# A change to a kernel

A Trainium2 kernel in raw Bass. Each change is traced through the code before it is run; then its result is given, and at the end why.

## The inputs

The reference program's inputs, by name, type and shape:

~~~text
x: float32 [4, 512, 512]
ctx_1024: float32 [4, 512, 256]
L0_xattn_in_proj_w: float32 [512, 256]
L0_xattn_conv_w: float32 [512, 4]
L0_xattn_conv_b: float32 [512]
L0_xattn_x_proj_w: float32 [48, 512]
L0_xattn_dt_proj_w: float32 [512, 16]
L0_xattn_dt_proj_b: float32 [512]
L0_xattn_A_log: float32 [512, 16]
L0_xattn_D: float32 [512]
L0_ffn_wa: float32 [512, 16]
L0_ffn_rg: float32 [16, 512, 256]
L0_ffn_rgb: float32 [16, 256]
L0_ffn_rw1: float32 [16, 512, 256]
L0_ffn_rb1: float32 [16, 256]
L0_ffn_rw2: float32 [16, 256, 512]
L0_ffn_rb2: float32 [16, 512]
L0_ffn_sg: float32 [2, 512, 256]
L0_ffn_sgb: float32 [2, 256]
L0_ffn_sw1: float32 [2, 512, 256]
L0_ffn_sb1: float32 [2, 256]
L0_ffn_sw2: float32 [2, 256, 512]
L0_ffn_sb2: float32 [2, 512]
~~~

## The kernel

This version passes the check below. Parts that the changes do not touch are left out, as marked.

~~~python
from contextlib import ExitStack
import concourse.bass as bass
from concourse import mybir
F32 = mybir.dt.float32
F32R = mybir.dt.float32r
I32 = mybir.dt.int32
U32 = mybir.dt.uint32
ALU = mybir.AluOpType
ACT = mybir.ActivationFunctionType
AX_X = mybir.AxisListType.X
P = 128
BANK = 512
B, L, D = 4, 512, 512
DM, DI, DS, DR, DC = 256, 512, 16, 16, 4
E, SH, F, TOPK = 16, 2, 256, 2
T = B * L
NT = T // P
LT = L // P
EC = DI // P
KC = D // P
MC = DM // P
FC = F // P
STEPS = B * DS
# ... lines 24 to 28 left out
XD = DR + 2 * DS
EPS = 1e-5
def kernel_body(nc, x, ctx_t, in_proj_t, conv_w, conv_b, x_proj_t, dt_proj_t, dt_b,
# ... lines 32 to 35 left out
    with ExitStack() as ctx:
        def sb(name, shape, dt=F32):
            return ctx.enter_context(nc.sbuf_tensor(name, shape, dt))
        def sem(name):
            return ctx.enter_context(nc.semaphore(name))
        ps = ctx.enter_context(nc.psum_tensor("ps", [P, 8, BANK], F32))
        r0 = sb("r0", [P, 10240])
        with ExitStack() as first:
            mem = first.enter_context(nc.sbuf_tensor("mem", [P, 3 * EC * T], F32))
            acc = first.enter_context(nc.sbuf_tensor("acc", [P, NT, DI], F32))
        split = sb("split", [P, 3 * EC * T])
        acc_again = sb("acc_again", [P, NT * DI])
        ru, rd, rt = (mem[:, i * EC * T:(i + 1) * EC * T] for i in range(3))
        split_u, split_d, split_t = (split[:, i * EC * T:(i + 1) * EC * T] for i in range(3))
        def view(region, start, *shape):
            n = 1
            for s in shape:
                n *= s
            v = region[:, start:start + n]
            if len(shape) == 2:
                v = v.rearrange("p (a b) -> p a b", b=shape[1])
            if len(shape) == 3:
                v = v.rearrange("p (a b c) -> p a b c", b=shape[1], c=shape[2])
            return v
# ... lines 60 to 69 stand in the diff
        one_e = view(r0, 4096, 2, EC, L)
        PROJ_BANK = DT_BANK = (0, 1, 4, 5)
        TURN_BANK = (6, 7, 2, 3)
        decay = view(r0, 0, 2, EC, L)
        state = view(r0, 4096, 2, EC, L)
        dbu_t = view(ru, 0, 2, LT, DI)
        cb = view(ru, 4096, CROWS, L)
# ... lines 77 to 83 left out
        Y_BANK = 4
        xb = (view(r0, 8192, LT, D), view(r0, 0, LT, D))
# ... lines 86 to 112 stand in the diff
        ident = sb("ident", [P, P])
        before = sb("before", [P, P])
        ones = sb("ones", [P, P])
        xproj_sb = sb("xproj_sb", [P, EC, XD])
# ... lines 117 to 119 left out
        dtb_sb = sb("dtb_sb", [P, EC])
        dskip_sb = sb("dskip_sb", [P, EC])
        nega = sb("nega", [P, EC, DS])
        bc = sb("bc", [P, NT, XD])
        wa_raw = sb("wa_raw", [P, KC, E])
        wa_rest = sb("wa_rest", [P, KC, E])
        wa_head = sb("wa_head", [P, KC, E])
        sbg_sb = sb("sbg_sb", [P, SH, FC])
        sb1_sb = sb("sb1_sb", [P, SH, FC])
        sb2_sb = sb("sb2_sb", [P, SH, D])
# ... lines 130 to 132 left out
        shift = sb("shift", [P, 4])
# ... lines 134 to 182 left out
        blk_load = sb("blk_load", [P, NBLK], I32)
        blk_slot = sb("blk_slot", [P, NBLK], I32)
# ... lines 185 to 196 stand in the diff
        ln2_stat ln2_aggr ln2_var ln2_rstd xn_ready xnt_ready xnt_copied base_xn base_ready logits_ready
        xn_even_stored xn_odd_stored b2s_made
        aff_ready top_made topf_made hot_made member_made rank_ready count_ready
        cnt_made nblk_made base_made place_made picked_made slotf_made slots_ready
# ... lines 201 to 207 stand in the diff
        S = {n: sem(n) for n in names}
        def tile(tensor, t):
            return tensor[:, bass.ds(t, 1)].rearrange("p o n -> p (o n)")
        def since(eng, semaphore, count):
            if not (isinstance(count, int) and count <= 0):
                eng.wait_ge(semaphore, count)
        def wait_apart(eng, semaphore, count):
            eng.wait_ge(semaphore, count)
            eng.sem_inc(S["waits_passed"], 1)
# ... lines 217 to 223 left out
        def _(sp):
# ... lines 225 to 235 left out
            sp.dma_start(wa_raw[:], wa).then_inc(s["loaded_shared"], 16)
            sp.dma_start(sbg_sb[:], s_bg).then_inc(s["loaded_shared"], 16)
            sp.dma_start(sb1_sb[:], s_b1).then_inc(s["loaded_shared"], 16)
            sp.dma_start(sb2_sb[:], s_b2.unsqueeze(0).to_broadcast([P, SH, D])).then_inc(s["loaded_shared"], 16)
            sp.wait_ge(s["u_ready"], NT)
            sp.dma_start(xb[0], x[0]).then_inc(s["x_even"], 16)
            for b in range(B):
                sp.wait_ge(s["xd_copied"], b + 1)
                sp.dma_start(cm_dram[b], x_dbl[DR + DS:XD, b]).then_inc(s["cm_stored"], 16)
            sp.wait_ge(s["cm_stored"], 16 * B)
            sp.wait_ge(s["dut_ready"], NT)
            for k in range(STEPS):
                if k >= CROWS:
                    sp.wait_ge(s["weighed_p"], pool_units(k - CROWS + 1))
# ... lines 250 to 262 stand in the diff
                    sp.wait_ge(s["gate_ready"], (b + 1) * EC)
                    sp.dma_start(xb[b % 2], x[b + 2]).then_inc(s["x_odd" if b % 2 else "x_even"], 16)
# ... lines 265 to 284 left out
                    wait_apart(sp, s["o_ready"], j - SLOTS + 1)
                load(down_w, r_down, "down", j, r)
# ... lines 287 to 302 stand in the diff
                for r in range(RING):
                    load_down(RING * jj + r, r)
# ... lines 305 to 310 left out
        def _(pool):
            s = S
            pool.memset(ident[:], 0.0).then_inc(s["consts_zeroed"], 1)
# ... lines 314 to 327 left out
            pool.dma_start(xn_dram[T:T + P, :], no_rows).then_inc(s["pad_stored"], 16)
            pool.dma_start(out[T:T + P, :], no_rows).then_inc(s["pad_stored"], 16)
# ... lines 330 to 332 left out
            pool.tensor_scalar(early_f[:], tok_f[:], float(T), 1.0, ALU.subtract, ALU.mult).then_inc(s["consts_made"], 1)
            pool.tensor_scalar(pad_f[:], tok_f[:, 0:1], float(T), 1.0, ALU.add, ALU.mult).then_inc(s["consts_made"], 1)
# ... lines 335 to 354 stand in the diff
                pool.tensor_tensor(rstd[:], var_eps[:], minus_half[:], ALU.pow).then_inc(s["ln1_rstd"], 1)
            less_lost(0)
# ... lines 357 to 362 left out
            pool.wait_ge(s["dut_copied_a"], NT // 4)
            pool.wait_ge(s["dut_copied_v"], NT // 4)
            pool.wait_ge(s["bc_copied"], B)
            def turned_product(k):
                t = (k // DS) * LT + LT - 1
                since(pool, s["dbu_ready"], EC * (k - 1))
                pool.tensor_scalar(dbu_t[:, k % 2, LT - 1], du_t[:, t], bc[:, t, DR + k % DS:DR + k % DS + 1],
                                   1.0, ALU.mult, ALU.mult).then_inc(s["dbut_made_p"], 1)
            def weigh(k):
                pool.wait_ge(s[f"cb_{k % CROWS}"], 16 * (k // CROWS + 1))
                for ec in on_pool(k):
# ... lines 374 to 379 stand in the diff
                if k == DS - 2:
                    pool.wait_ge(s["dut_copied_a"], NT // 2)
                    pool.wait_ge(s["dut_copied_v"], NT // 2)
# ... lines 383 to 390 stand in the diff
                pool.tensor_tensor(rstd2[:], var_eps2[:], minus_half[:], ALU.pow).then_inc(s["ln2_rstd"], 1)
            def base(b):
                for lt in range(LT):
                    t = b * LT + lt
                    pool.wait_ge(s["xn_ready"], t + 1)
# ... lines 396 to 415 stand in the diff
            rstd_second(2)
            base(2)
            rstd_second(3)
            base(3)
            def store_base(t):
                pool.wait_ge(s["so_added"], t + 1)
                pool.dma_start(out[t * P:(t + 1) * P, :], acc[:, t]).then_inc(s["early_stored" if t < NT // 2 else "late_stored"], 16)
# ... lines 423 to 459 left out
        def _(act):
# ... lines 461 to 467 left out
            def last_tap(i):
                act.wait_ge(s["proj_ready"], i + 1)
                since(act, s["u_ready"], i - 3)
                act.activation(conv[:, i % 4], ps[:, PROJ_BANK[i % 4]], ACT.Identity, bias=convb_sb[:, i % EC:i % EC + 1],
                               scale=convw_sb[:, i % EC, DC - 1:DC]).then_inc(s["conv_first"], 1)
            def silu(i):
                b, ec = i // EC, i % EC
                act.wait_ge(s["conv_done"], i + 1)
                act.activation(u[:, b, ec], conv[:, i % 4], ACT.Silu).then_inc(s["u_ready"], 1)
            def copy_x_dbl(b):
                act.wait_ge(s["xd_ready"], b + 1)
                act.copy(x_dbl[0:XD, b], ps[0:XD, 2]).then_inc(s["xd_copied"], 1)
            def copy_bc(b):
# ... lines 481 to 499 stand in the diff
                    last_tap(i + 1)
                silu(i)
# ... lines 502 to 504 left out
            def exponential(b):
                since(act, s["relu_less"], b - 1)
                for ec in range(EC):
                    act.wait_ge(s["dt_ready"], b * EC + ec + 1)
                    act.activation(e_abs[:, b % 2, ec], ps[:, DT_BANK[ec]], ACT.Abs,
                                   bias=dtb_sb[:, ec:ec + 1]).then_inc(s["abs_made"], 1)
                act.wait_ge(s["abs_made"], EC * (b + 1))
                act.activation(e_abs[:, b % 2], e_abs[:, b % 2], ACT.Exp, scale=-1.0).then_inc(s["exp_made"], 1)
# ... lines 513 to 533 left out
            act.wait_ge(s["cm_stored"], 16 * B)
            copy_du(3)
            act.wait_ge(s["nega_made"], 2)
            act.wait_ge(s["delta_ready"], B)
            def decays(k):
# ... lines 539 to 545 stand in the diff
                for lt in A_TILES:
# ... lines 547 to 552 stand in the diff
            for k in range(1, STEPS):
# ... lines 554 to 564 stand in the diff
                    t = b * LT + lt
                    act.wait_ge(s["xnt_ready"], t + 1)
                    if b >= 2:
                        act.wait_ge(s["sh_ready"], SH * FC * (b - 1))
                        act.wait_ge(s["scores_ready"], b - 1)
                    act.copy(one_pass(x_head[b % 2][:, :, lt * P:(lt + 1) * P]), ps[:, SIDE_BANK[lt]].rearrange(
                        "p (k n) -> p k n", n=P)).then_inc(s["xnt_copied"], 1)
            def gelu(i):
                q = i % (SH * FC)
                act.wait_ge(s["sh_ready"], i + 1)
                since(act, s["sy_ready"], i - 1)
                act.activation(sg[:, i % 2], ps[:, 2 * (i % 2)], ACT.Gelu,
                               bias=sbg_sb[:, q // FC, q % FC:q % FC + 1]).then_inc(s["sg_ready"], 1)
            def hidden_heads(i):
                q = i % (SH * FC)
                act.wait_ge(s["sy_ready"], i + 1)
                act.copy(one_pass(sy_head[:, q]), sy_raw[:, q]).then_inc(s["syh_made"], 1)
            def copy_scores(b):
                act.wait_ge(s["scores_ready"], b + 1)
                since(act, s["logits_ready"], LT * (b - 1))
                act.copy(scores[b % 2], ps[0:E, SIDE_BANK[1]]).then_inc(s["scores_copied"], 1)
            def copy_logits(first, last):
                act.wait_ge(s["logits_ready"], LT * (last + 1))
# ... lines 588 to 605 stand in the diff
            copy_scores(0)
            gelu(3)
# ... lines 608 to 676 left out
        def _(dve):
            s = S
            for i in range(NT):
                dve.wait_ge(s["conv_first"], i + 1)
                c, ec = conv[:, i % 4], i % EC
                for back in range(1, DC):
                    if back > 1:
                        dve.wait_ge(s["conv_tap"], (DC - 2) * i + back - 1)
                    dve.scalar_tensor_tensor(
                        out=c[:, back:L], in0=ps[:, PROJ_BANK[i % 4], 0:L - back],
                        scalar=convw_sb[:, ec, DC - 1 - back:DC - back], in1=c[:, back:L],
                        op0=ALU.mult, op1=ALU.add).then_inc(s["conv_done" if back == DC - 1 else "conv_tap"], 1)
# ... lines 689 to 698 stand in the diff
                                         op1=ALU.subtract).then_inc(s["lost_made"], 1)
# ... lines 700 to 709 stand in the diff
            def delta_u(b):
# ... lines 711 to 717 stand in the diff
                    dve.bn_stats(stats[:, ec], xb[b % 2][:, ec]).then_inc(s["ln1_stat"], 1)
                dve.wait_ge(s["ln1_stat"], EC * (b + 1))
# ... lines 720 to 722 left out
                since(dve, s["gate_ready"], EC * b)
                dve.tensor_scalar(var_eps[:], meanvar[:, :, 1], EPS, None, ALU.add).then_inc(s["ln1_var"], 1)
                dve.wait_ge(s["ln1_rstd"], b + 1)
                dve.scalar_tensor_tensor(out=shift[:], in0=meanvar[:, :, 0], scalar=-1.0, in1=rstd[:],
                                         op0=ALU.mult, op1=ALU.mult).then_inc(s["ln1_ready"], 1)
# ... lines 728 to 731 left out
                    dve.tensor_copy(du_t[:, t], ps[:, TURN_BANK[lt]]).then_inc(s["dut_copied_v"], 1)
# ... lines 733 to 750 left out
            copy_du(1)
            copy_du(2)
# ... lines 753 to 759 stand in the diff
                    since(dve, s["y_turned"], EC * (k - 2) + ec + 2)
                    dve.wait_ge(s["decay_ready"], EC * k + ec + 2)
                    dve.wait_ge(s["dbu_ready"], EC * k + ec + 2)
                    dve.tensor_tensor_scan(state[:, half, ec:ec + 2].rearrange("p e l -> p (e l)"),
                                           decay[:, half, ec:ec + 2].rearrange("p e l -> p (e l)"),
                                           ps[:, ec:ec + 2].rearrange("p e l -> p (e l)"), 0.0, ALU.mult,
                                           ALU.add).then_inc(s["state_ready"], 2)
            def weigh(k):
                dve.wait_ge(s[f"cb_{k % CROWS}"], 16 * (k // CROWS + 1))
# ... lines 769 to 779 stand in the diff
            for k in range(STEPS):
# ... lines 781 to 795 stand in the diff
                    dve.bn_stats(stats2[:, lt], acc[:, t]).then_inc(s["ln2_stat"], 1)
                    dve.wait_ge(s["ln2_stat"], t + 1)
                    dve.bn_aggr(meanvar2[:, lt], stats2[:, lt]).then_inc(s["ln2_aggr"], 1)
            def normed(b):
# ... lines 800 to 805 stand in the diff
                    dve.wait_ge(s["base_xn"], LT * (b - 1))
                for lt in range(LT):
                    dve.tensor_scalar(xn[b % 2][:, lt], acc[:, b * LT + lt], meanvar2[:, lt, 0:1], rstd2[:, lt:lt + 1],
                                      ALU.subtract, ALU.mult).then_inc(s["xn_ready"], 1)
            def token_rests(b):
                for lt in range(LT):
                    t = b * LT + lt
                    dve.wait_ge(s["xnt_copied"], t + 1)
                    cols = slice(lt * P, (lt + 1) * P)
                    dve.tensor_tensor(one_pass(x_rest[b % 2][:, :, cols]), ps[:, SIDE_BANK[lt]].rearrange("p (k n) -> p k n", n=P),
                                      x_head[b % 2][:, :, cols], ALU.subtract).then_inc(s["xr_made"], 1)
# ... lines 817 to 819 left out
                dve.tensor_tensor(one_pass(sy_rest[:, q]), sy_raw[:, q], sy_head[:, q], ALU.subtract).then_inc(s["syr_made"], 1)
# ... lines 821 to 832 left out
                    dve.tensor_tensor(acc[:, t], ps[:, 6 + lt % 2], acc[:, t], ALU.add).then_inc(s["so_added"], 1)
# ... lines 834 to 941 left out
            every, early, late = range(LT), range(LT // 2), range(LT // 2, LT)
# ... lines 943 to 1040 left out
        def _(pe):
            s = S
            def project_in(b):
                pe.wait_ge(s[f"ctx_{b}"], 16)
                for ec in range(EC):
                    i = b * EC + ec
                    since(pe, s["conv_done"], i - 3)
                    for mc in range(MC):
                        mm = pe.matmul(ps[:, PROJ_BANK[i % 4]], inp_sb[:, mc, ec * P:(ec + 1) * P],
                                       ctx_sb[:, mc, b * L:(b + 1) * L], start=(mc == 0), stop=(mc == MC - 1))
                    mm.then_inc(s["proj_ready"], 1)
            def project_x(b):
                pe.wait_ge(s["u_ready"], EC * (b + 1))
                since(pe, s["xd_copied"], b)
                for ec in range(EC):
# ... lines 1056 to 1074 stand in the diff
                    since(pe, s["relu_made"], EC * (b - 1) + ec + 1)
                    pe.matmul(ps[:, DT_BANK[ec]], dtproj_sb[:, ec * P:(ec + 1) * P], x_dbl[0:DR, b],
                              start=True, stop=True).then_inc(s["dt_ready"], 1)
            def turn_du(b):
                if b < 2:
                    pe.wait_ge(s["du_made"], b + 1)
# ... lines 1081 to 1087 stand in the diff
                    since(pe, s["dut_copied_v" if lt % 2 else "dut_copied_a"], 2 * (b - 1) + lt // 2 + 1)
                    for ec in range(EC):
                        mm = pe.transpose(ps[:, TURN_BANK[lt], ec * P:(ec + 1) * P], u[:, b, ec, lt * P:(lt + 1) * P], ident[:])
                    mm.then_inc(s["dut_ready"], 1)
            pe.wait_ge(s["loaded_first"], 16 * 3)
            project_in(0)
            pe.wait_ge(s["loaded_scan"], 16 * 5)
            pe.wait_ge(s["consts_made"], 2)
            for b in range(1, B):
# ... lines 1097 to 1108 left out
            pe.wait_ge(s["dut_copied_a"], NT // 2)
            pe.wait_ge(s["dut_copied_v"], NT // 2)
            def products(k, ecs):
                pe.wait_ge(s["dbut_made_p"], k + 1)
                pe.wait_ge(s["dbut_made_a"], len(A_TILES) * (k + 1))
                for ec in ecs:
                    since(pe, s["state_ready"], EC * (k - 1) + ec + 1)
# ... lines 1116 to 1145 stand in the diff
                since(pe, s["logits_copied"], b - 1)
# ... lines 1147 to 1156 stand in the diff
                    pe.wait_ge(s["scores_copied"], b)
                for lt in range(LT):
                    pe.wait_ge(s["xn_ready"], b * LT + lt + 1)
                    for kc in range(KC):
                        mm = pe.transpose(ps[:, SIDE_BANK[lt], kc * P:(kc + 1) * P], xn[b % 2][:, lt, kc * P:(kc + 1) * P], ident[:])
                    mm.then_inc(s["xnt_ready"], 1)
            def split_product(to, operands, first=True, last=True):
                n = len(operands)
                for i, (l_head, l_rest, r_head, r_rest) in enumerate(operands):
                    pe.matmul(to, one_pass(l_head), one_pass(r_head), start=(first and i == 0), stop=False)
                    pe.matmul(to, one_pass(l_head), one_pass(r_rest), start=False, stop=False)
                    mm = pe.matmul(to, one_pass(l_rest), one_pass(r_head), start=False,
                                   stop=(last and i == n - 1))
                return mm
            def logits(b):
                pe.wait_ge(s["xr_made"], LT * (b + 1))
                if b + 1 < B:
                    pe.wait_ge(s["gated"], LT * (b + 2))
                split_product(ps[0:E, SIDE_BANK[1]],
                              [(wa_head[:, kc], wa_rest[:, kc], x_head[b % 2][:, kc], x_rest[b % 2][:, kc])
                               for kc in range(KC)]).then_inc(s["scores_ready"], 1)
            def turn_logits(b):
                pe.wait_ge(s["scores_copied"], b + 1)
                if b == 2:
                    pe.wait_ge(s["xr_made"], LT * B)
                for lt in range(LT):
                    t = b * LT + lt
                    pe.transpose(ps[:, SIDE_BANK[0], t * E:(t + 1) * E], scores[b % 2][:, lt * P:(lt + 1) * P],
                                 ident[0:E, 0:E]).then_inc(s["logits_ready"], 1)
# ... lines 1186 to 1192 stand in the diff
                    col = part * F + fc * P
                    mm = split_product(ps[:, 2 * (i % 2) + part],
                                       [(sup_head[:, e, kc, col:col + P], sup_rest[:, e, kc, col:col + P],
                                         x_head[b % 2][:, kc], x_rest[b % 2][:, kc]) for kc in range(KC)])
# ... lines 1197 to 1203 stand in the diff
                for lt in tiles:
                    t = b * LT + lt
                    since(pe, s["so_added"], t - 1)
                    cols = slice(lt * P, (lt + 1) * P)
                    for q in range(SH * FC):
                        pe.wait_ge(s["syr_made"], SH * FC * b + q + 1)
                        mm = split_product(ps[:, 6 + lt % 2],
                                           [(sy_head[:, q, cols], sy_rest[:, q, cols], sdown_head[:, q // FC, q % FC],
                                             sdown_rest[:, q // FC, q % FC])], first=(q == 0), last=(q == SH * FC - 1))
                    mm.then_inc(s["so_ready"], 1)
            def count_and_rank():
                pe.wait_ge(s["member_made"], 1)
                for t in range(NT):
                    mm = pe.matmul(ps[:, SIDE_BANK[0], 0:E], one_pass(ones[:]), one_pass(member[:, t]), start=(t == 0), stop=(t == NT - 1))
                mm.then_inc(s["count_ready"], 1)
                pe.matmul(ps[:, SIDE_BANK[1], 0:NT * E], one_pass(before[:]), one_pass(member[:].rearrange("p t e -> p (t e)")), start=True, stop=False)
                for t in range(NT - 1):
                    mm = pe.matmul(ps[:, SIDE_BANK[1], (t + 1) * E:NT * E], one_pass(ones[:]),
                                   one_pass(member[:, t:t + 1]).to_broadcast([P, NT - 1 - t, E]), start=False, stop=(t == NT - 2))
                mm.then_inc(s["rank_ready"], 1)
            def list_pairs(g):
# ... lines 1225 to 1227 left out
                    pe.wait_ge(s["cnt_made"], 1)
                for i in range(GROUP):
# ... lines 1230 to 1238 stand in the diff
            up_shared(1)
            up_shared(2)
            pe.wait_ge(s["war_made"], 1)
# ... lines 1242 to 1246 left out
            turn_gates(2)
# ... lines 1248 to 1282 left out
            def turn_tokens(j, r, round_):
                pe.wait_ge(s[f"xg_{r}"], 16 * (round_ + 1))
                since(pe, s["xgt_copied"], j - 1)
                for kc in range(KC):
                    mm = pe.transpose(ps[:, 4 + r % 2, kc * P:(kc + 1) * P], xg[:, r, kc * P:(kc + 1) * P], ident[:])
                mm.then_inc(s["xgt_ready"], 1)
            def up(j, r, round_):
# ... lines 1290 to 1293 left out
                for kc in range(KC):
                    mm = pe.matmul(ps[:, r % 2], xgt[:, r % 2, kc * P:(kc + 1) * P], up_weights(slot_j, kc),
                                   start=(kc == 0), stop=(kc == KC - 1))
                mm.then_inc(s["h_ready"], 1)
            def turn_hidden(j, r):
                pe.wait_ge(s["hy_ready"], j + 1)
                since(pe, s["hyt_copied"], j - 1)
                for fc in range(FC):
                    mm = pe.transpose(ps[:, 2 + r % 2, fc * P:(fc + 1) * P], hy[:, r % 2, fc * P:(fc + 1) * P], ident[:])
                mm.then_inc(s["hyt_ready"], 1)
            def down(j, r, round_):
# ... lines 1305 to 1308 left out
                for fc in range(FC):
                    mm = pe.matmul(ps[:, 6 + r % 2], hyt[:, r % 2, fc * P:(fc + 1) * P], down_weights(slot_j, fc),
# ... lines 1311 to 1380 left out
~~~

## The check

Each version is built for the chip and then run in the instruction-level simulator with its race detector on. The run must end, and the outputs must be finite and agree with the reference within bounds. A version can fail by a data race, a semaphore race, a deadlock, NaN or inf, wrong values, a read of memory that it has not written, or a refusal by the build. The simulator fills memory that was never written with NaN and refuses most reads of bytes that still belong to an earlier tile.

## Change 1, to the kernel above

~~~diff
--- before.py
+++ after.py
@@ -60,10 +60,10 @@
         ctx_sb = view(rt, 0, MC, T)
         inp_sb = view(rt, MC * T, MC, DI)
         u = view(ru, 0, B, EC * L).rearrange("p b (e l) -> p b e l", l=L)
-        delta = view(rd, 0, EC, T)
+        delta = view(rd, 0, B, EC * L).rearrange("p b (e l) -> p b e l", l=L)
         du_t = view(rt, 0, NT, DI)
         x_dbl = view(rt, 3 * T, B, L)
-        d_u = view(r0, 4096, 2, EC, L)
+        d_u = acc[:].rearrange("p t d -> p (t d)").rearrange("p (b e l) -> p b e l", e=EC, l=L)
         no_rows = view(rd, 7680, D)
         conv = view(r0, 8192, 4, L)
         e_abs = view(r0, 0, 2, EC, L)
@@ -86,27 +86,32 @@
         xn = (view(r0, 6144, LT, D), view(r0, 2048, LT, D))
         gate = view(r0, 4096, EC, L)
         SIDE_BANK = (4, 5, 6, 7)
-        x_head, x_rest = (tuple(view(split_d, (2 * i + part) * KC * L, KC, L) for i in range(2)) for part in range(2))
-        sup_raw = view(rt, 0, SH, KC * 2 * F).rearrange("p s (k f) -> p s k f", k=KC)
-        sup_head, sup_rest = (view(split_u, part * SH * KC * 2 * F, SH, KC * 2 * F).rearrange("p s (k f) -> p s k f", k=KC)
-                              for part in range(2))
-        sdown_raw = view(rt, SH * FC * D, SH, FC * D).rearrange("p s (c d) -> p s c d", c=FC)
-        sdown_head, sdown_rest = (view(split_t, part * SH * FC * D, SH, FC * D).rearrange("p s (c d) -> p s c d", c=FC)
-                                  for part in range(2))
-        sy_raw = view(rt, 2 * SH * FC * D + SH * FC * L, SH * FC, L)
-        sy_head, sy_rest = (view(split_t, 2 * SH * FC * D + part * SH * FC * L, SH * FC, L) for part in range(2))
+        x_head, x_rest = (tuple(view(split_u, (2 * i + part) * KC * L, KC, L) for i in range(2)) for part in range(2))
+        UPS, DOWNS = SH * KC * 2 * F, SH * FC * D
+        HALF = UPS // SH // 2
+        sup_raw, sdown_raw = view(rt, 0, UPS), view(rt, UPS, DOWNS)
+        sup_head_all, sup_rest_all = view(split_d, 0, UPS), view(split_t, 0, UPS)
+        sdown_head_all, sdown_rest_all = view(split_d, UPS, DOWNS), view(split_t, UPS, DOWNS)
+        sup_head, sup_rest = (v.rearrange("p (s k f) -> p s k f", s=SH, k=KC) for v in (sup_head_all, sup_rest_all))
+        sdown_head, sdown_rest = (v.rearrange("p (s c d) -> p s c d", s=SH, c=FC) for v in (sdown_head_all, sdown_rest_all))
+        sy_raw = view(rt, UPS + DOWNS, SH * FC, L)
+        sy_head, sy_rest = (view(region, UPS + DOWNS, SH * FC, L) for region in (split_d, split_t))
+        gates_of = (view(rd, UPS + DOWNS, EC, L), gate, gate, gate)
+        GATE_BANK = ((0, 1, 2, 3), SIDE_BANK, SIDE_BANK, SIDE_BANK)
+        SPLIT_AT = {2 * DS + 8: 0, 2 * DS + 11: 1, 2 * DS + 14: 2, 3 * DS + 1: 3, 3 * DS + 8: 4, 3 * DS + 11: 5}
         def one_pass(ap):
             return ap.bitcast(F32R)
         UP = KC * 2 * F
         up_w = view(r0, 0, SLOTS, UP)
         xg = view(r0, 10240 - RING * D, RING, D)
-        B2_AT = EC * T - E // 2 * D
-        LATE_AT = B2_AT + E * D + E * 2 * F
+        B1_AT = EC * T - E // 2 * D
+        B2_AT = B1_AT + E * 2 * F
+        LATE_AT = B2_AT + E * D
         down_w = view(mem, 0, SLOTS, FC * D).rearrange("p s (c d) -> p s c d", c=FC)
         b2_all = view(mem, B2_AT, E, D)
         xgt = view(mem, LATE_AT, 2, D)
         hyt = view(mem, LATE_AT + 4 * D, 2, F)
-        b1_all = view(acc_again, 0, E, 2 * F)
+        b1_all = view(mem, B1_AT, E, 2 * F)
         hb = view(mem, LATE_AT + 2 * D, 2, 2 * F)
         hg = view(mem, LATE_AT + 4 * D + 4 * F, 2, F)
         hy = view(mem, LATE_AT + 4 * D + 6 * F, 2, F)
@@ -185,12 +190,12 @@
         ids = sb("ids", [P, NBLK], U32)
         row_w = sb("row_w", [P, NBLK])
         names = """
-        waits_passed loaded_first loaded_scan loaded_b1 loaded_b2 loaded_shared loaded_sdown
+        waits_passed loaded_first loaded_scan loaded_b1 loaded_b2 loaded_shared loaded_sup loaded_sdown
         ctx_0 ctx_1 ctx_2 ctx_3
         consts_zeroed consts_made dskip_made nega_made
         proj_ready conv_first conv_tap conv_done u_ready
         xd_ready xd_copied bc_ready bc_copied dt_ready relu_made abs_made exp_made onep_made lost_made
-        ln_made relu_less delta_ready du_made du_last dut_ready dut_copied_a dut_copied_v dsk_ready dsk_copied
+        ln_made relu_less delta_ready du_made du_last dut_ready dut_copied_a dut_copied_v
         decay_zeroed decay_ready dbut_made_p dbut_made_a dbu_ready state_ready weighed_p weighed_v y_turned y_drained
         cm_stored cb_0 cb_1 cb_2 cb_3 cb_4 cb_5 cb_6 cb_7
         x_even x_odd ln1_stat ln1_aggr ln1_var ln1_rstd ln1_ready gate_ready gt_ready gated x1_ready
@@ -201,7 +206,7 @@
         wsum_made weights_ready
         blkc_made new_made bar_made run_made blocks_ready slotrow_made rowhot_made blkhot_made blkval_made group_listed ids_listed ids_ready
         early_stored late_stored pad_stored
-        sh_ready sg_ready sy_ready syh_made syr_made suph_made supr_made sdh_made sdr_made wah_made war_made xr_made scores_ready scores_copied logits_copied so_ready so_added
+        sh_ready sg_ready sy_ready syh_made syr_made wh_made wr_made wah_made war_made xr_made scores_ready scores_copied logits_copied so_ready so_added
         up_0 up_1 up_2 up_3 down_0 down_1 down_2 down_3 xg_0 xg_1 xg_2 xg_3 xgt_ready xgt_copied h_ready
         hb_ready hg_ready hy_ready hyt_ready hyt_copied o_ready yb_ready y_ready y_even y_odd
         """.split()
@@ -250,13 +255,14 @@
                     sp.wait_ge(s["weighed_v"], vector_units(k - CROWS + 1))
                 sp.dma_start(cb[:, k % CROWS], cm_dram[k // DS, k % DS].unsqueeze(0).to_broadcast([P, L])).then_inc(
                     s[f"cb_{k % CROWS}"], 16)
-                if k == 3 * DS:
+                if k == 2 * DS + 4:
                     sp.wait_ge(s["dbu_ready"], EC * 2 * DS)
-                    sp.dma_start(sup_raw, s_up).then_inc(s["loaded_shared"], 16)
+                    sp.dma_start(sup_raw.rearrange("p (s n) -> p s n", s=SH), s_up.rearrange("p s k f -> p s (k f)")).then_inc(s["loaded_sup"], 16)
+                if k == 3 * DS + 4:
+                    sp.wait_ge(s["dbu_ready"], EC * 3 * DS)
+                    sp.dma_start(sdown_raw.rearrange("p (s n) -> p s n", s=SH), s_down.rearrange("p s c d -> p s (c d)")).then_inc(s["loaded_sdown"], 16)
             sp.wait_ge(s["state_ready"], EC * STEPS)
             sp.dma_start(xb[1], x[1]).then_inc(s["x_odd"], 16)
-            sp.wait_ge(s["supr_made"], SH)
-            sp.dma_start(sdown_raw, s_down).then_inc(s["loaded_sdown"], 16)
             for b in range(B):
                 if b + 2 < B:
                     sp.wait_ge(s["x1_ready"], (b + 1) * LT)
@@ -287,16 +293,15 @@
             for j in range(SLOTS):
                 load_up(j, j)
             sp.wait_ge(s["sh_ready"], SH * FC * (B - 1))
-            sp.dma_start(b2_all[:, E // 2:E], r_b2[E // 2:E].unsqueeze(0).to_broadcast([P, E // 2, D])).then_inc(s["loaded_b2"], 16)
-            sp.wait_ge(s["early_stored"], 16 * NT // 2)
-            sp.dma_start(b1_all[:, 0:E // 2], r_b1[0:E // 2].unsqueeze(0).to_broadcast([P, E // 2, 2 * F])).then_inc(s["loaded_b1"], 16)
-            sp.wait_ge(s["sh_ready"], SH * FC * B)
             for j in range(SLOTS):
                 load_down(j, j)
+            sp.wait_ge(s["sh_ready"], SH * FC * B)
+            for part in range(2):
+                es = slice(part * E // 2, (part + 1) * E // 2)
+                sp.dma_start(b1_all[:, es], r_b1[es].unsqueeze(0).to_broadcast([P, E // 2, 2 * F])).then_inc(s["loaded_b1"], 16)
+            sp.dma_start(b2_all[:, E // 2:E], r_b2[E // 2:E].unsqueeze(0).to_broadcast([P, E // 2, D])).then_inc(s["loaded_b2"], 16)
             sp.wait_ge(s["so_ready"], NT)
             sp.dma_start(b2_all[:, 0:E // 2], r_b2[0:E // 2].unsqueeze(0).to_broadcast([P, E // 2, D])).then_inc(s["loaded_b2"], 16)
-            sp.wait_ge(s["late_stored"], 16 * NT // 2)
-            sp.dma_start(b1_all[:, E // 2:E], r_b1[E // 2:E].unsqueeze(0).to_broadcast([P, E // 2, 2 * F])).then_inc(s["loaded_b1"], 16)
             for j in range(2, RING):
                 load_up(j + 2, (j + 2) % RING)
             with sp.Fori(1, (NBLK - 2) // RING) as jj:
@@ -335,20 +340,19 @@
             pool.wait_ge(s["loaded_scan"], 16 * 5)
             for b in range(B):
                 pool.wait_ge(s["u_ready"], EC * (b + 1))
-                since(pool, s["dsk_ready"], LT * (b - 1))
                 for ec in range(EC):
-                    pool.tensor_scalar(d_u[:, b % 2, ec], u[:, b, ec], dskip_sb[:, ec:ec + 1], 1.0,
+                    pool.tensor_scalar(d_u[:, b, ec], u[:, b, ec], dskip_sb[:, ec:ec + 1], 1.0,
                                        ALU.mult, ALU.mult).then_inc(s["dskip_made"], 1)
             def less_lost(b):
                 pool.wait_ge(s["lost_made"], b + 1)
                 pool.wait_ge(s["relu_made"], EC * (b + 1))
-                d = delta[:, :, b * L:(b + 1) * L]
+                d = delta[:, b]
                 pool.tensor_tensor(d, d, e_abs[:, b % 2], ALU.subtract).then_inc(s["relu_less"], 1)
             def delta_u(b):
                 pool.wait_ge(s["delta_ready"], b + 1)
                 pool.wait_ge(s["xd_ready"], b + 1)
                 pool.wait_ge(s["dskip_made"], EC * (b + 1))
-                pool.tensor_tensor(u[:, b], delta[:, :, b * L:(b + 1) * L], u[:, b], ALU.mult).then_inc(s["du_made"], 1)
+                pool.tensor_tensor(u[:, b], delta[:, b], u[:, b], ALU.mult).then_inc(s["du_made"], 1)
             def rstd_first(b):
                 pool.wait_ge(s["ln1_var"], b + 1)
                 since(pool, s["gate_ready"], EC * b)
@@ -374,6 +378,16 @@
                     pool.wait_ge(s["state_ready"], EC * k + 2 * (ec // 2) + 2)
                     pool.tensor_tensor(state[:, k % 2, ec], state[:, k % 2, ec], cb[:, k % CROWS], ALU.mult).then_inc(
                         s["weighed_p"], 1)
+            def rest(to, value, head, made):
+                pool.tensor_tensor(one_pass(to), value, head, ALU.subtract).then_inc(s[made], 1)
+            def weight_rests(c):
+                pool.wait_ge(s["wh_made"], c + 1)
+                if c < 4:
+                    cols = slice(c * HALF, (c + 1) * HALF)
+                    rest(sup_rest_all[:, cols], sup_raw[:, cols], sup_head_all[:, cols], "wr_made")
+                else:
+                    cols = slice((c - 4) * HALF, (c - 3) * HALF)
+                    rest(sdown_rest_all[:, cols], sdown_raw[:, cols], sdown_head_all[:, cols], "wr_made")
             turned_product(0)
             turned_product(1)
             for k in range(STEPS):
@@ -383,8 +397,13 @@
                 if k + 2 < STEPS:
                     turned_product(k + 2)
                 weigh(k)
-            pool.wait_ge(s["loaded_shared"], 16 * 5)
-            pool.tensor_tensor(sb2_sb[:, 0], sb2_sb[:, 0], sb2_sb[:, 1], ALU.add).then_inc(s["b2s_made"], 1)
+                if k == 2 * DS:
+                    pool.wait_ge(s["loaded_shared"], 16 * 4)
+                    pool.tensor_tensor(sb2_sb[:, 0], sb2_sb[:, 0], sb2_sb[:, 1], ALU.add).then_inc(s["b2s_made"], 1)
+                    pool.wait_ge(s["wah_made"], 1)
+                    rest(wa_rest[:], wa_raw[:], wa_head[:], "war_made")
+                if k in SPLIT_AT:
+                    weight_rests(SPLIT_AT[k])
             pool.wait_ge(s["b2s_made"], 1)
             def rstd_second(b):
                 pool.wait_ge(s["ln2_var"], b + 1)
@@ -396,20 +415,10 @@
                     pool.tensor_tensor(acc[:, t], acc[:, t], xn[b % 2][:, lt], ALU.add).then_inc(s["base_xn"], 1)
                     pool.wait_ge(s["base_xn"], t + 1)
                     pool.tensor_tensor(acc[:, t], acc[:, t], sb2_sb[:, 0], ALU.add).then_inc(s["base_ready"], 1)
-            def rest(to, value, head, made):
-                pool.tensor_tensor(one_pass(to), value, head, ALU.subtract).then_inc(s[made], 1)
-            pool.wait_ge(s["wah_made"], 1)
-            rest(wa_rest[:], wa_raw[:], wa_head[:], "war_made")
-            for e in range(SH):
-                pool.wait_ge(s["suph_made"], e + 1)
-                rest(sup_rest[:, e], sup_raw[:, e], sup_head[:, e], "supr_made")
-                if e == 0:
-                    rstd_second(0)
+            rstd_second(0)
             rstd_first(1)
             base(0)
             rstd_second(1)
-            pool.wait_ge(s["sdh_made"], 1)
-            rest(sdown_rest, sdown_raw, sdown_head, "sdr_made")
             rstd_first(2)
             base(1)
             rstd_first(3)
@@ -481,19 +490,11 @@
                 act.wait_ge(s["bc_ready"], b + 1)
                 act.copy(bc[:, b * LT:(b + 1) * LT].rearrange("p t c -> p (t c)"),
                          ps[:, 3, 0:LT * XD]).then_inc(s["bc_copied"], 1)
-            def copy_d_u(t):
-                act.wait_ge(s["dsk_ready"], t + 1)
-                act.copy(acc[:, t], ps[:, 6 + t % 2]).then_inc(s["dsk_copied"], 1)
             def copies(b, part):
                 if part == 1:
                     copy_x_dbl(b)
-                    copy_d_u(LT * b)
                 if part == 2:
-                    copy_d_u(LT * b + 1)
                     copy_bc(b)
-                if part == 3:
-                    copy_d_u(LT * b + 2)
-                    copy_d_u(LT * b + 3)
             last_tap(0)
             for i in range(NT):
                 if i + 1 < NT:
@@ -539,7 +540,7 @@
                 b, n = k // DS, k % DS
                 for ec in range(EC):
                     since(act, s["state_ready"], EC * (k - 2) + ec + 1)
-                    act.activation(decay[:, k % 2, ec, 1:L], delta[:, ec, b * L + 1:(b + 1) * L], ACT.Exp,
+                    act.activation(decay[:, k % 2, ec, 1:L], delta[:, b, ec, 1:L], ACT.Exp,
                                    scale=nega[:, ec, n:n + 1]).then_inc(s["decay_ready"], 1)
             def turned_products(k):
                 since(act, s["dbu_ready"], EC * (k - 1))
@@ -547,6 +548,19 @@
                     t = (k // DS) * LT + lt
                     act.activation(dbu_t[:, k % 2, lt], du_t[:, t], ACT.Copy,
                                    scale=bc[:, t, DR + k % DS:DR + k % DS + 1]).then_inc(s["dbut_made_a"], 1)
+            def drain(b):
+                act.wait_ge(s["y_turned"], EC * DS * (b + 1))
+                for lt in range(LT):
+                    act.copy(acc[:, b * LT + lt], ps[:, Y_BANK + lt]).then_inc(s["y_drained"], 1)
+            def weight_heads(c):
+                if c < 4:
+                    act.wait_ge(s["loaded_sup"], 16)
+                    cols = slice(c * HALF, (c + 1) * HALF)
+                    act.copy(one_pass(sup_head_all[:, cols]), sup_raw[:, cols]).then_inc(s["wh_made"], 1)
+                else:
+                    act.wait_ge(s["loaded_sdown"], 16)
+                    cols = slice((c - 4) * HALF, (c - 3) * HALF)
+                    act.copy(one_pass(sdown_head_all[:, cols]), sdown_raw[:, cols]).then_inc(s["wh_made"], 1)
             turned_products(0)
             decays(0)
             turned_products(1)
@@ -554,11 +568,20 @@
                 decays(k)
                 if k + 1 < STEPS:
                     turned_products(k + 1)
+                if k % DS == 2 and k > DS:
+                    drain(k // DS - 1)
+                if k == 2 * DS:
+                    act.wait_ge(s["loaded_shared"], 16 * 4)
+                    act.copy(one_pass(wa_head[:]), wa_raw[:]).then_inc(s["wah_made"], 1)
+                if k in SPLIT_AT:
+                    weight_heads(SPLIT_AT[k])
             def gates(b):
                 act.wait_ge(s["ln1_ready"], b + 1)
+                if b == 0:
+                    act.wait_ge(s["decay_ready"], EC * STEPS)
                 since(act, s["gt_ready"], LT * b)
                 for ec in range(EC):
-                    act.activation(gate[:, ec], xb[b % 2][:, ec], ACT.Silu, bias=shift[:, ec:ec + 1],
+                    act.activation(gates_of[b][:, ec], xb[b % 2][:, ec], ACT.Silu, bias=shift[:, ec:ec + 1],
                                    scale=rstd[:, ec:ec + 1]).then_inc(s["gate_ready"], 1)
             def turn_normed(b):
                 for lt in range(LT):
@@ -588,18 +611,12 @@
                 act.copy(aff[:, first * LT:(last + 1) * LT].rearrange("p t e -> p (t e)"),
                          ps[:, SIDE_BANK[0], first * LT * E:(last + 1) * LT * E]).then_inc(s["logits_copied"], 1)
             act.preload_act_table(ACT.Silu)
-            act.wait_ge(s["loaded_shared"], 16 * 5)
-            act.copy(one_pass(wa_head[:]), wa_raw[:]).then_inc(s["wah_made"], 1)
-            act.wait_ge(s["y_turned"], EC * STEPS)
             gates(0)
-            act.copy(one_pass(sup_head[:, 0]), sup_raw[:, 0]).then_inc(s["suph_made"], 1)
-            act.copy(one_pass(sup_head[:, 1]), sup_raw[:, 1]).then_inc(s["suph_made"], 1)
+            drain(B - 1)
             turn_normed(0)
             gates(1)
             gelu(0)
             gelu(1)
-            act.wait_ge(s["loaded_sdown"], 16)
-            act.copy(one_pass(sdown_head), sdown_raw).then_inc(s["sdh_made"], 1)
             hidden_heads(0)
             gelu(2)
             hidden_heads(1)
@@ -689,10 +706,7 @@
             def one_and_lost(b):
                 e_b, one_b = e_abs[:, b % 2], one_e[:, b % 2]
                 dve.wait_ge(s["exp_made"], b + 1)
-                if b < 2:
-                    dve.wait_ge(s["dsk_ready"], LT * (B - 2 + b + 1))
-                else:
-                    dve.wait_ge(s["delta_ready"], b - 1)
+                since(dve, s["delta_ready"], b - 1)
                 dve.tensor_scalar(one_b, e_b, 1.0, None, ALU.add).then_inc(s["onep_made"], 1)
                 dve.wait_ge(s["onep_made"], b + 1)
                 dve.scalar_tensor_tensor(out=e_b, in0=one_b, scalar=-1.0, in1=e_b, op0=ALU.add,
@@ -700,10 +714,10 @@
             def relu(b):
                 for ec in range(EC):
                     dve.wait_ge(s["abs_made"], b * EC + ec + 1)
-                    dve.tensor_scalar(delta[:, ec, b * L:(b + 1) * L], ps[:, DT_BANK[ec]], dtb_sb[:, ec:ec + 1], 0.0,
+                    dve.tensor_scalar(delta[:, b, ec], ps[:, DT_BANK[ec]], dtb_sb[:, ec:ec + 1], 0.0,
                                       ALU.add, ALU.max).then_inc(s["relu_made"], 1)
             def add_logarithm(b):
-                d = delta[:, :, b * L:(b + 1) * L]
+                d = delta[:, b]
                 dve.wait_ge(s["ln_made"], b + 1)
                 dve.wait_ge(s["relu_less"], b + 1)
                 dve.tensor_tensor(d, one_e[:, b % 2], d, ALU.add).then_inc(s["delta_ready"], 1)
@@ -711,7 +725,7 @@
                 dve.wait_ge(s["delta_ready"], b + 1)
                 dve.wait_ge(s["xd_ready"], b + 1)
                 dve.wait_ge(s["dskip_made"], EC * (b + 1))
-                dve.tensor_tensor(u[:, b], delta[:, :, b * L:(b + 1) * L], u[:, b], ALU.mult).then_inc(s["du_last"], 1)
+                dve.tensor_tensor(u[:, b], delta[:, b], u[:, b], ALU.mult).then_inc(s["du_last"], 1)
             def first_norm(b):
                 dve.wait_ge(s["x_odd" if b % 2 else "x_even"], 16 * (b // 2 + 1))
                 for ec in range(EC):
@@ -753,7 +767,6 @@
             dve.wait_ge(s["cm_stored"], 16 * B)
             copy_du(3)
             dve.wait_ge(s["bc_copied"], B)
-            dve.wait_ge(s["dsk_copied"], NT)
             def scans(k):
                 half = k % 2
                 for ec in range(0, EC, 2):
@@ -769,11 +782,6 @@
                 dve.wait_ge(s["state_ready"], EC * (k + 1))
                 dve.tensor_tensor(state[:, k % 2, EC - 1], state[:, k % 2, EC - 1], cb[:, k % CROWS], ALU.mult).then_inc(
                     s["weighed_v"], 1)
-            def drain(b):
-                dve.wait_ge(s["y_turned"], EC * DS * (b + 1))
-                for lt in range(LT):
-                    t = b * LT + lt
-                    dve.tensor_tensor(acc[:, t], ps[:, Y_BANK + lt], acc[:, t], ALU.add).then_inc(s["y_drained"], 1)
             for half in range(2):
                 dve.memset(decay[:, half, :, 0:1], 0.0).then_inc(s["decay_zeroed"], 1)
             dve.wait_ge(s["decay_zeroed"], 2)
@@ -781,15 +789,12 @@
                 scans(k)
                 if k % 2 == 1:
                     weigh(k - 1)
-                if k % DS == 1 and k > DS:
-                    drain(k // DS - 1)
-            drain(B - 1)
             def gate_and_add(b, tiles):
                 for lt in tiles:
                     t = b * LT + lt
-                    dve.wait_ge(s["y_drained"], NT)
+                    dve.wait_ge(s["y_drained"], t + 1)
                     dve.wait_ge(s["gt_ready"], t + 1)
-                    dve.tensor_tensor(acc[:, t], ps[:, SIDE_BANK[lt]], acc[:, t], ALU.mult).then_inc(s["gated"], 1)
+                    dve.tensor_tensor(acc[:, t], ps[:, GATE_BANK[b][lt]], acc[:, t], ALU.mult).then_inc(s["gated"], 1)
                     dve.wait_ge(s["gated"], t + 1)
                     dve.tensor_tensor(acc[:, t], acc[:, t], xb[b % 2][:, lt], ALU.add).then_inc(s["x1_ready"], 1)
                     dve.wait_ge(s["x1_ready"], t + 1)
@@ -800,6 +805,8 @@
                 dve.wait_ge(s["ln2_aggr"], LT * (b + 1))
                 dve.tensor_scalar(var_eps2[:], meanvar2[:, :, 1], EPS, None, ALU.add).then_inc(s["ln2_var"], 1)
                 dve.wait_ge(s["ln2_rstd"], b + 1)
+                if b == 0:
+                    dve.wait_ge(s["y_turned"], EC * STEPS)
                 if b >= 2:
                     dve.wait_ge(s["xn_odd_stored" if b % 2 else "xn_even_stored"], 16 * LT * (b // 2))
                     dve.wait_ge(s["xnt_ready"], LT * (b - 1))
@@ -1056,19 +1063,11 @@
                     mm = pe.matmul(ps[0:XD, 2], xproj_sb[:, ec, :], u[:, b, ec],
                                    start=(ec == 0), stop=(ec == EC - 1))
                 mm.then_inc(s["xd_ready"], 1)
-                for lt in range(LT):
-                    t = b * LT + lt
-                    pe.wait_ge(s["dskip_made"], EC * (b + 1))
-                    since(pe, s["dsk_copied"], t - 1)
-                    for ec in range(EC):
-                        mm = pe.transpose(ps[:, 6 + t % 2, ec * P:(ec + 1) * P], d_u[:, b % 2, ec, lt * P:(lt + 1) * P], ident[:])
-                    mm.then_inc(s["dsk_ready"], 1)
-                    if lt == 1:
-                        pe.wait_ge(s["xd_copied"], b + 1)
-                        since(pe, s["bc_copied"], b)
-                        for i in range(LT):
-                            mm = pe.transpose(ps[:, 3, i * XD:(i + 1) * XD], x_dbl[0:XD, b, i * P:(i + 1) * P], ident[0:XD, 0:XD])
-                        mm.then_inc(s["bc_ready"], 1)
+                pe.wait_ge(s["xd_copied"], b + 1)
+                since(pe, s["bc_copied"], b)
+                for i in range(LT):
+                    mm = pe.transpose(ps[:, 3, i * XD:(i + 1) * XD], x_dbl[0:XD, b, i * P:(i + 1) * P], ident[0:XD, 0:XD])
+                mm.then_inc(s["bc_ready"], 1)
             def project_dt(b):
                 pe.wait_ge(s["xd_copied"], b + 1)
                 for ec in range(EC):
@@ -1081,7 +1080,6 @@
                 else:
                     pe.wait_ge(s["du_last"], b - 1)
                 if b == 0:
-                    pe.wait_ge(s["dsk_copied"], NT)
                     pe.wait_ge(s["bc_copied"], B)
                 for lt in range(LT):
                     t = b * LT + lt
@@ -1116,30 +1114,25 @@
                     for lt in range(LT):
                         mm = pe.transpose(ps[:, ec, lt * P:(lt + 1) * P], dbu_t[:, k % 2, lt, ec * P:(ec + 1) * P], ident[:])
                     mm.then_inc(s["dbu_ready"], 1)
+            def seed(b):
+                pe.wait_ge(s["dskip_made"], EC * (b + 1))
+                for lt in range(LT):
+                    since(pe, s["y_drained"], LT * (b - 1) + lt + 1)
+                    for ec in range(EC):
+                        pe.matmul(ps[:, Y_BANK + lt, ec * P:(ec + 1) * P], d_u[:, b, ec, lt * P:(lt + 1) * P], ident[:],
+                                  is_transpose=True, start=(ec == 0), stop=False)
             def sum_states(k, ecs):
-                b, n = k // DS, k % DS
+                n = k % DS
                 for ec in ecs:
                     if ec in on_pool(k):
                         pe.wait_ge(s["weighed_p"], pool_units(k) + ec + 1)
                     else:
                         pe.wait_ge(s["weighed_v"], vector_units(k) + 1)
                     for lt in range(LT):
-                        if n == 0 and ec == 0:
-                            since(pe, s["y_drained"], LT * (b - 1) + lt + 1)
                         mm = pe.matmul(ps[:, Y_BANK + lt, ec * P:(ec + 1) * P], state[:, k % 2, ec, lt * P:(lt + 1) * P],
-                                       ident[:], is_transpose=True, start=(n == 0 and ec == 0),
+                                       ident[:], is_transpose=True, start=False,
                                        stop=(n == DS - 1 and ec == EC - 1))
                     mm.then_inc(s["y_turned"], 1)
-            early, late = range(EC // 2), range(EC // 2, EC)
-            products(0, range(EC))
-            products(1, range(EC))
-            for k in range(STEPS):
-                if k + 2 < STEPS:
-                    products(k + 2, early)
-                sum_states(k, early)
-                if k + 2 < STEPS:
-                    products(k + 2, late)
-                sum_states(k, late)
             def turn_gates(b):
                 pe.wait_ge(s["gate_ready"], EC * (b + 1))
                 since(pe, s["xr_made"], LT * b)
@@ -1147,10 +1140,28 @@
                 if b == 2:
                     pe.wait_ge(s["so_added"], LT)
                 for lt in range(LT):
+                    if b == 0:
+                        pe.wait_ge(s["state_ready"], EC * (STEPS - 1) + lt // 2 * 2 + 2)
                     for ec in range(EC):
-                        mm = pe.transpose(ps[:, SIDE_BANK[lt], ec * P:(ec + 1) * P], gate[:, ec, lt * P:(lt + 1) * P], ident[:])
+                        mm = pe.transpose(ps[:, GATE_BANK[b][lt], ec * P:(ec + 1) * P], gates_of[b][:, ec, lt * P:(lt + 1) * P], ident[:])
                     mm.then_inc(s["gt_ready"], 1)
+            early, late = range(EC // 2), range(EC // 2, EC)
+            products(0, range(EC))
+            products(1, range(EC))
+            for k in range(STEPS):
+                if k + 2 < STEPS:
+                    products(k + 2, early)
+                if k % DS == 0:
+                    seed(k // DS)
+                if k == STEPS - 1:
+                    turn_gates(0)
+                sum_states(k, early)
+                if k + 2 < STEPS:
+                    products(k + 2, late)
+                sum_states(k, late)
             def turn_normed(b):
+                if b == 0:
+                    pe.wait_ge(s["y_drained"], NT)
                 if b in (1, 2):
                     pe.wait_ge(s["logits_copied"], b)
                 if b == 3:
@@ -1186,7 +1197,8 @@
             def up_shared(i):
                 b, q = i // (SH * FC), i % (SH * FC)
                 e, fc = q // FC, q % FC
-                since(pe, s["supr_made"], e + 1 if b == 0 else 0)
+                if i == 0:
+                    pe.wait_ge(s["wr_made"], len(SPLIT_AT))
                 pe.wait_ge(s["xr_made"], LT * (b + 1))
                 since(pe, s["sy_ready"], i - 1)
                 for part in range(2):
@@ -1197,7 +1209,6 @@
                 mm.then_inc(s["sh_ready"], 1)
             def down_shared(b, tiles=range(LT)):
                 if b == 0:
-                    pe.wait_ge(s["sdr_made"], 1)
                     pe.wait_ge(s["xr_made"], LT * 2)
                 if b == 1:
                     pe.wait_ge(s["xr_made"], LT * B)
@@ -1230,9 +1241,7 @@
                     mm = pe.matmul(ps[:, SIDE_BANK[0], 0:2 * NBLK], row_hot[:, g % 2, i], blk_val[:, g % 2, i],
                                    start=(g == 0 and i == 0), stop=(g == 2 * TOPK - 1 and i == GROUP - 1))
                 mm.then_inc(s["ids_listed" if g == 2 * TOPK - 1 else "group_listed"], 1)
-            pe.wait_ge(s["loaded_shared"], 16 * 5)
-            pe.wait_ge(s["y_drained"], NT)
-            turn_gates(0)
+            pe.wait_ge(s["loaded_shared"], 16 * 4)
             turn_normed(0)
             up_shared(0)
             turn_gates(1)
~~~

### Trace

1. Hunks in order.
   - `delta` becomes batch-major in `rd`. `d_u` moves from `r0` 4096 onto `acc`.
   - `x_head`/`x_rest` move to `split_u`. Weight heads go to `split_d`, and rests to `split_t` over the raw weights. `gates_of`, `GATE_BANK` and `SPLIT_AT` are new. `b1_all` moves from `acc_again` into `mem`.
   - Semaphores: `dsk_*`, `suph/supr/sdh/sdr_made` go; `loaded_sup`, `wh_made`, `wr_made` come.
   - SP: the weight loads move to k=36 and k=52. The tail order of down, b1 and b2 changes.
   - Pool: no `dsk_ready` wait; `weight_rests` run inside the scan.
   - ACT: `copy_d_u` goes; `drain` and `weight_heads` join the scan loop.
   - DVE: waits on `dsk_*` and the drain go; `normed(0)` gains `y_turned`.
   - PE: d_u transposes become `seed` in banks 4-7. `turn_gates(0)` runs at k=63 in banks 0-3. `loaded_shared` drops to 64.

2. Address map, fp32 per partition. Each region is 8192 long. UPS=4096, DOWNS=2048, HALF=1024.
   - `rd`: up heads 0-4096, down heads 4096-6144, `sy_head` and `gates_of[0]` 6144-8192.
   - `rt`: up raw/rest 0-4096, down raw/rest 4096-6144, sy 6144-8192.
   - `mem`: down_w from 0, b1 4096-12288, b2 12288-20480, LATE 20480-24576. LATE_AT is the old value, so nothing runs off the end.

3. Do the heads overwrite live `delta`? `delta[:, b]` is 2048 long at 2048*b.
   - Chunks 0-3 (k=40,43,46,49) cover b=0,1, last read by `decays(31)`, which ACT knows complete through its later `state_ready` waits, since the scans waited for `decay_ready`.
   - Chunks 4,5 (k=56,59) cover b=2, last read by `decays(47)`.
   - Other readers of `delta` (`less_lost`, `add_logarithm`, `delta_u`) end before `turn_du`, which waits on `du_made`/`du_last`.
   - Batch 3's bytes take the gate only after `act.wait_ge(s["decay_ready"], EC * STEPS)`.
   - `no_rows` at 7680: old `delta[:, 3, 1536:]` and new `delta[:, 3, 3]` are the same bytes, written by the same relu.

4. Do the weight loads overwrite live `du_t`? Tiles 0-7 are `rt` 0-4096. SP waits `dbu_ready` >= 128, so products 0-31 are complete, and they consumed every turned product of batches 0 and 1. At k=52 it waits 192, which frees tiles 8-11. Neither wait needs a cb row not yet sent.

5. In-place rests: ACT reads raw after `loaded_sup` (chunks 4,5 after `loaded_sdown`) and raises `wh_made`. Pool waits `c + 1`, subtracts elementwise in place, and raises `wr_made`. Six chunks give 6; `up_shared(0)` waits `len(SPLIT_AT)` = 6, and PE order carries that to `down_shared`. The four remaining shared loads give 64, matching every printed `loaded_shared` wait. At k=32 Pool waits `wah_made`, which ACT raises after `turned_products(33)`. That needs `dbu_ready` 128 and nothing later from Pool.

6. Does `seed` write a live bank? At k=0, the PE has waited for all `dut_copied_*` (banks 6,7). All `du_made`/`du_last` imply the relu and abs reads of banks 4,5 are over. `start=(ec == 0)` clears the bank's bits; ec 1-3 then overwrite clear columns, and later state transposes add. The Trainium skill says fp32 transposes set the bits, and that a write without the first flag adds where set. `sum_states` has `start=False` throughout, so the seed survives. This replaces the former add of acc.

7. Could the seed and drain wait on each other? `seed(1)` at k=16 wants `y_drained` 1..4. ACT drains batch 0 at its k=18, after `decays(18)` (scan 16) and `turned_products(19)` (`dbu_ready` 72).
   - Before seed, PE has issued products(17) in full, all of `sum_states(15)` (`y_turned` 64) and products(18, early).
   - Scan 16 needs only `y_turned` of k=14; scan 17 needs that of k=15.
   - So ACT reaches `drain(0)`. The same arithmetic holds at k=32 and 48. No cycle.

8. `d_u` on `acc`: `drain(b)` writes exactly `d_u[b]`'s bytes. It waits `y_turned` 64*(b+1), and the PE issued seed(b) before those transposes. The Trainium skill says matmuls complete in program order. Pool's writes reach the seed through `dskip_made`. With `d_u` gone from `r0`, `one_e` 0 and 1 have no earlier owner there, so the dropped waits guard nothing.

9. Removed `dsk_*` waits in `project_x`: these were PE waiting on ACT parts 1-3. The new code waits only on `xd_copied` from part 1, so a new stall is not created. Banks 2 and 3 keep `xd_copied` and `bc_copied`; banks 6 and 7 lose only the d_u users.

10. `turn_gates(0)` at k=63: bank lt was read by `scans(63)` in pairs. The wait is 252+2 for lt 0,1 and 252+4 for lt 2,3, which matches the `then_inc(..., 2)`. `gates(0)` precedes `drain(3)` on ACT, so it needs no `sum_states(63)`. `first_norm(0)`'s call site is left out; its operands are loaded before the scan. DVE reads banks 0-3 before `up_shared(0)`, because `xr_made` 4 descends from `gated` 4.

11. Dropping the `y_drained` NT wait to t+1: batch 0's tiles were drained at k=18. Side banks are guarded by `pe.wait_ge(s["y_drained"], NT)`. `xn[0]` covers part of `state`, and `y_turned` 256 precedes it. `gates(1)` writes `r0` 4096-6144 only after `drain(3)`. `x_head` covers `dbu_t` and `cb`, whose readers ended before the same drain.

12. Tail loads: down_w takes `x_head[0]`/`x_rest[0]` after `sh_ready` 12, the condition the former b2 half had for those tiles. b1 takes `x_head[1]`, `x_rest[1]` and the up heads after 16. Could `logits(3)` still read them? Its place on PE is left out; yet SP has already loaded expert blocks, and choosing them needs the routing made from those logits. b2's upper half covers up rests (after 16); its lower half covers down and sy heads (after `so_ready` NT). LATE lies on down and sy rests, freed by the same `so_ready` chain.

13. Open: consumers of `loaded_b1` and `early/late_stored`, and the layout of `s_up` that `(k f)` must merge, are in lines left out. No printed line contradicts them.

14. Weighing: the riskiest access is the seed into banks 4-7, closed by `since(pe, s["y_drained"], LT * (b - 1) + lt + 1)`; next is b1 over `x_head[1]`, closed by `sh_ready` 16 plus the routing dependence. No printed line leads to a failure, so the version is expected to pass.

Verdict before the run: it passes the check (chance of passing: 77 in 100).

### Result

The version passed the check. It also gave the right result on a Trainium2 chip.

## Why change 1 passed

A near version failed with a data race:

~~~text
RaceCondition: Single-core race (core 0)
WRITE(r0) without proper synchronization with prior op READ(r0) which is PE instruction #2257, but this WRITE is only synchronized with PE instructions through #2256.
Prior Instruction I-9359 :  PE Matmult wait:S[weighed_p]>=221 out=[dt.float32@ps_set+2048:[[4096, 128], [1, 128]]] in=[dt.float32@ident_set:[[128, 128], [1, 128]], dt.float32@r0_set+6144:[[10240, 128], [1, 128]]] start_tensor_calc=False stop_tensor_calc=False is_transpose=True tile_size=(128, 128) tile_position=(0, 0) 
[cut]
~~~

From that version to this one:

~~~diff
--- before.py
+++ after.py
@@ -806,4 +806,6 @@
                 dve.tensor_scalar(var_eps2[:], meanvar2[:, :, 1], EPS, None, ALU.add).then_inc(s["ln2_var"], 1)
                 dve.wait_ge(s["ln2_rstd"], b + 1)
+                if b == 0:
+                    dve.wait_ge(s["y_turned"], EC * STEPS)
                 if b >= 2:
                     dve.wait_ge(s["xn_odd_stored" if b % 2 else "xn_even_stored"], 16 * LT * (b // 2))
~~~

The change lets batch 0's gating finish before PE has summed the last states. `turn_gates(0)` is now issued before `sum_states(63)`, and `gate_and_add` asks of `y_drained` only t+1, which `drain(0)` gives at k=18. So DVE can reach `normed(0)` while PE still reads the last states. `xn[0]` is `view(r0, 6144, LT, D)`, which is exactly `state[:, 1]`, the half that k=63 uses.

The closing line is `dve.wait_ge(s["y_turned"], EC * STEPS)` under `if b == 0`: 256 means every `sum_states` group has completed.

The near version lacks those two lines, and the message names the result: a write to `r0` against PE instruction #2257, a Matmult reading `r0_set+6144` into `ps_set+2048`, bank 4. Its `weighed_p>=221` fits k=63, ec=0. The writer is cut off, but the added wait stands directly before the `xn[0]` `tensor_scalar` writes, and with it the version passes. Being synchronized only through #2256 fits `turn_gates(0)`, issued just before.

Before the change, `drain(B - 1)` on DVE waited for the same 256, and `gate_and_add` waited for `y_drained` NT. The rule is the code's: a buffer laid over another needs its writes ordered after the other's last accesses, here by a wait that covers the last reader. Engines run in parallel and order only through semaphores, as the Trainium skill's architecture page states.

The trace in hindsight. The forecast was right. Step 11 decided it: "`xn[0]` covers part of `state`, and `y_turned` 256 precedes it", though step 14 ranked the seed as the riskiest access.

Step 9 is false in "The new code waits only on `xd_copied` from part 1": `since(pe, s["bc_copied"], b)` also waits, on part 2 of the earlier batch. `project_x` also lost its wait on Pool's `dskip_made`, which is now in `seed`.

Step 12 rested on unprinted routing lines for `logits(3)`, and the value of `SLOTS` is not printed. Step 13's doubts about `loaded_b1`, the stores and the `s_up` layout are settled for this version by the simulator pass and the right result on the chip.

To carry over. When a change moves a drain to another engine or loosens its wait, list every later write into bytes the old wait also protected, and find for each a wait that counts the last read of those bytes.
